# A change to a kernel

A Trainium2 kernel in raw Bass for eight cores. Each change is traced through the code before it is run; then its result is given, and at the end why.

## The inputs

From the reference program:

~~~python
kernel_name = 'mk_hybrid_d1_jaxref_1024_0c121e'
~~~

The reference program's inputs, by name, type and shape, before any split over the cores:

~~~text
L0_attn_a_x: float32 [8, 4096, 1024]
L0_attn_a_Wq: float32 [2048, 1024]
L0_attn_a_Wkv_down: float32 [64, 1024]
L0_attn_a_Wk_up: float32 [2048, 64]
L0_attn_a_Wv_up: float32 [2048, 64]
L0_attn_a_Wo: float32 [1024, 2048]
L0_attn_b_W_A: float32 [1024, 1024]
L0_attn_b_W_B: float32 [1024, 1024]
L0_attn_b_W_C: float32 [1024, 1024]
L0_ffn_signatures_raw: float32 [64, 1024]
L0_ffn_knot_values: float32 [8]
L0_ffn_temperature: float32 [1]
L0_ffn_compress_w1: float32 [1024, 256]
L0_ffn_compress_b1: float32 [256]
L0_ffn_compress_w2: float32 [256, 2]
L0_ffn_compress_b2: float32 [2]
L0_ffn_spline_w1: float32 [64, 2, 16]
L0_ffn_spline_b1: float32 [64, 16]
L0_ffn_spline_w2: float32 [64, 16, 1]
L0_ffn_spline_b2: float32 [64, 1]
L0_ffn_directions: float32 [64, 1024]
L0_ffn_norm_gamma: float32 [1024]
L0_ffn_norm_beta: float32 [1024]
L0_ffn_output_scale: float32 [1]
~~~

## The kernel

This version passes the check below. Parts that the changes do not touch are left out, as marked.

~~~python
import numpy as np
from contextlib import ExitStack
import concourse.bass as bass
import concourse.mybir as mybir
from concourse.bass_utils import run_bass_kernel_spmd
F32 = mybir.dt.float32
BF16 = mybir.dt.bfloat16
AF = mybir.ActivationFunctionType
ALU = mybir.AluOpType
AX = mybir.AxisListType
T = 4096
D = 1024
NH = 8
HD = 256
KVR = 64
# ... lines 16 to 22 stand in the diff
    "sp_u1 sp_u2 sp_us sp_uu sq_a sq_p sq_v st_a st_p t1_ld t3_a t3_p tc_a th_a tr_a tr_p wb_ld "
    "wk_ld wo_p wo_w wq_a wq_ld0 wq_ld1 wq_ld2 wq_ld3 wq_p wv_ld x2_v xb_a xb_p xn_ld0 xn_ld1 xn_ld2 "
    "xn_ld3 xn_ld4 xn_ld5 xn_ld6 y_v z_v "
).split()
def build_nc():
    nc = bass.Bass("TRN2", target_bir_lowering=False)
    I = {}
    def inp(name, shape, dt=F32):
        I[name] = nc.dram_tensor(name, shape, dt, kind="ExternalInput").ap()
    inp("x", [T, D])
    inp("wq", [NH * HD, D]); inp("wkvT", [128, 8 * 128])
    inp("wku", [128, 16 * KVR]); inp("wvu", [128, 16 * KVR])
    inp("woT", [NH * HD, D])
    inp("wa", [D, D]); inp("waT", [D, D])
    inp("wb", [D, D]); inp("wbT", [D, D])
    inp("wc", [D, D]); inp("wcT", [D, D])
    inp("sraw", [64, D]); inp("knots", [1, 8]); inp("temp", [1, 1])
    inp("cw1", [128, 8 * 256]); inp("cb1c", [128, 2]); inp("cw2", [256, 2])
    inp("cb2", [128, 4]); inp("spl", [64, 65]); inp("dirs", [64, D])
    inp("gam", [128, D]); inp("bet", [128, D]); inp("osc", [1, 1])
    inp("idn", [128, 128]); inp("onesr", [1, 128]); inp("w8", [128, 8])
    inp("ind8", [64, 8]); inp("cj", [128, 8])
    xout = nc.dram_tensor("xout", [T, D], F32, kind="ExternalOutput").ap()
    xres = nc.dram_tensor("xres", [T, D], F32, kind="Internal").ap()
    def dscr(name, shape, dt):
        return nc.dram_tensor(name, shape, dt, kind="Internal").ap()
    m16_d = dscr("m16_d", [D, D], BF16)
    m32_d = dscr("m32_d", [D, D], BF16)
    m64_d = dscr("m64_d", [D, D], BF16)
    m128_d = dscr("m128_d", [D, D], BF16)
    m256_d = dscr("m256_d", [D, D], BF16)
    with ExitStack() as stack:
        def sbt(name, shape, dt=F32):
            return stack.enter_context(nc.sbuf_tensor(name, shape, dt))
        def pst(name, shape, dt=F32):
            return stack.enter_context(nc.psum_tensor(name, shape, dt))
        idn_b = sbt("idn_b", [128, 128], BF16)
        onesr_f = sbt("onesr_f", [1, 128])
        w8_f = sbt("w8_f", [128, 8])
        cj_t = sbt("cj_t", [128, 8])
        dkn = sbt("dkn", [128, 8])
        itemp = sbt("itemp", [128, 1])
        oscb = sbt("oscb", [128, 1])
        thsc = sbt("thsc", [128, 1])
        cb1_c = sbt("cb1_c", [128, 2])
        cb2_t = sbt("cb2_t", [128, 4])
        sigsT = sbt("sigsT", [128, 8 * 72], BF16)
        spl_b = sbt("spl_b", [64, 65], BF16)
        cw2_b = sbt("cw2_b", [128, 2 * 2], BF16)
        srow = sbt("srow", [1, 32])
        isig = sbt("isig", [128, 8])
        isg2 = isig[:, 6:7]
        isg4 = isig[:, 7:8]
        uf = [sbt(f"uf{w}", [128, 8]) for w in range(3)]
        spv = sbt("spv", [128, 16])
        negC = sbt("negC", [128, 32])
        lmx = sbt("lmx", [128, 16])
        epsv = sbt("epsv", [128, 1])
        halfv = sbt("halfv", [128, 2])
        mhalfv = sbt("mhalfv", [128, 2])
        onesq = sbt("onesq", [128, 128])
        ind2 = sbt("ind2", [128, 2], BF16)
        mxb = sbt("mxb", [128, 40], BF16)
        mcol = sbt("mcol", [128, 1])
        mdg = sbt("mdg", [128, 40])
        bn6 = sbt("bn6", [128, 48])
        mvb = sbt("mvb", [128, 64])
        mvv = mvb.rearrange("p (i s) -> p i s", s=2)
        rsd = sbt("rsd", [128, 32])
        nbs = sbt("nbs", [128, 32])
        s1A, ssA, m2A, veA, rsA, nbA = [sbt(f"lnA{i}", [128, 2]) for i in range(6)]
        s1B, ssB, m2B, veB, rsB, muB = [sbt(f"lnB{i}", [128, 2]) for i in range(6)]
        s1C, ssC, m2C, veC, rsC, nbC = [sbt(f"lnC{i}", [128, 2]) for i in range(6)]
        cps = sbt("cps", [128, 4])
        cpt = sbt("cpt", [128, 4])
        tcl = sbt("tcl", [128, 16])
        tcc = sbt("tcc", [128, 16])
        sga = isig[:, 4:5]
        sba = isig[:, 5:6]
        gts = sbt("gts", [128, 16])
# ... lines 103 to 123 left out
        S = {n: stack.enter_context(nc.semaphore(n)) for n in SEMS}
# ... lines 125 to 129 left out
        xnv = f8(xn)
# ... lines 131 to 166 left out
        def dve_setup(v, part):
            sv = S["set_v"]
            if part == 0:
                v.wait_ge(S["cst_sp"], 16 * N_CST_SP)
                v.tensor_tensor(srow[0:1, 16:23], srow[0:1, 1:8], srow[0:1, 0:7], ALU.subtract).then_inc(sv, 1)
                v.tensor_scalar_add(srow[0:1, 26:27], srow[0:1, 8:9], 1e-6).then_inc(sv, 1)
                v.wait_ge(sv, 2)
                v.reciprocal(srow[0:1, 24:25], srow[0:1, 26:27]).then_inc(sv, 1)
                v.tensor_copy(srow[0:1, 23:24], srow[0:1, 0:1]).then_inc(sv, 1)
                v.tensor_copy(srow[0:1, 25:26], srow[0:1, 9:10]).then_inc(sv, 1)
                sraw = SUF[0:64, 3072:4096]
                v.tensor_single_scalar(SUF[0:64, 0:D], sraw, 0.3, ALU.is_gt).then_inc(sv, 1)
                v.tensor_single_scalar(SUF[0:64, 1024:2048], sraw, -0.3, ALU.is_lt).then_inc(sv, 1)
                v.wait_ge(sv, 7)
                v.tensor_tensor(SUF[0:64, 2048:3072], SUF[0:64, 0:D], SUF[0:64, 1024:2048],
                                ALU.subtract).then_inc(sv, 1)
            elif part == 1:
                v.wait_ge(S["set_p"], 1)
                v.tensor_copy(dkn[:, 0:8], psB[:, 1536:1544]).then_inc(sv, 1)
                v.tensor_copy(itemp[:], psB[:, 1544:1545]).then_inc(sv, 1)
                v.tensor_copy(oscb[:], psB[:, 1545:1546]).then_inc(sv, 1)
                v.wait_ge(sv, 10)
                v.tensor_scalar_mul(thsc[:], itemp[:], 0.5).then_inc(sv, 1)
            elif part == 2:
                v.wait_ge(sv, 8)
                v.wait_ge(S["set_p"], 2)
                v.tensor_single_scalar(SUF[0:8, 0:D], psB[0:8, 0:1024], 0.0, ALU.is_gt).then_inc(sv, 1)
                v.tensor_single_scalar(SUF[0:8, 1024:2048], psB[0:8, 0:1024], 0.0, ALU.is_lt).then_inc(sv, 1)
                v.wait_ge(sv, 14)
                v.wait_ge(S["set_g"], 1)
                v.tensor_tensor(SUF[0:8, 2048:3072], SUF[0:8, 0:D], SUF[0:8, 1024:2048],
                                ALU.subtract).then_inc(sv, 1)
            else:
                v.wait_ge(S["set_p"], 3)
                v.tensor_copy(sigsT[:], psB_b[:, 3072:3648]).then_inc(sv, 1)
# ... lines 202 to 223 left out
        SET_V = {-1: 0, 1: 1, 2: 2, 4: 3}
# ... lines 225 to 238 left out
        wkn = BIG2[:, 14336:15360]
        SQB = SCR.bitcast(BF16)[:, 10240:12288]
        def XT(i):
            z = i % NXB
            return SCR[:, z * 1024:(z + 1) * 1024] if z < 5 else SCB.bitcast(F32)[:, (z - 3) * 1024:(z - 2) * 1024]
        def XNT(i):
            return SCB[:, (i % 4) * 1024:(i % 4 + 1) * 1024]
        def sqb(n):
            return SQB[:, (n % NSQ) * 512:(n % NSQ + 1) * 512]
        def TP(i):
            return psA_b[:, (i % 2) * 1024:(i % 2 + 1) * 1024]
        def pr_bank(g):
            return psA[:, 1024 + (g % 2) * 512:1536 + (g % 2) * 512]
        def pr_dst(nb, c):
            if c == 0:
                return latT[:, nb * 512:(nb + 1) * 512]
            return qTp[:, (4 * nb + c - 1) * 512:(4 * nb + c) * 512]
        def sp_front(y):
            for i in range(NT):
                if i >= NXB:
                    y.wait_ge(S["l1_ap"], i - NXB + 1)
                y.dma_start(out=XT(i), in_=I["x"][i * 128:(i + 1) * 128, :]).then_inc(S[f"xn_ld{i % NXB}"], 16)
                if i == 3:
                    sp_setup(y)
        def pool_front_loads(g):
            g.dma_start(out=idn_b[:], in_=I["idn"]).then_inc(S["id_ld"], 16)
            g.dma_start(out=wkn, in_=I["wku"]).then_inc(S["wk_ld"], 16)
            for q in range(4):
                g.dma_start(out=WQN[:, q * 4096:(q + 1) * 4096].rearrange("p (c n) -> p c n", c=4),
                            in_=I["wq"].rearrange("(c p) n -> p c n", p=128)[:, q * 4:(q + 1) * 4, :]
                            ).then_inc(S[f"wq_ld{q}"], 16)
            g.dma_start(out=WKVB, in_=I["wkvT"]).then_inc(S["kv_ld"], 16)
            pool_setup_loads(g)
            g.dma_start(out=wvn, in_=I["wvu"]).then_inc(S["wv_ld"], 16)
        def pool_front(g):
            for n in range(40):
                nb, c = divmod(n, 5)
                wait_pr_free(g, n)
                if n >= NSQ:
                    g.wait_ge(S["bd_p"], n - NSQ + 1)
                sl = pr_dst(nb, c)
                g.tensor_tensor(sqb(n), sl, sl, ALU.mult).then_inc(S["bd_g"], 1)
            g.wait_ge(S["pr_p"], 40)
            g.memset(ub[0], 0.03125).then_inc(S["sp_i"], 1)
            g.memset(ub[1], 0.03125).then_inc(S["sp_i"], 1)
            g.dma_start(out=f8(WN[0]), in_=dram8(I["wa"])).then_inc(S["sn_ld0"], 16)
            g.wait_ge(S["l1_ap"], 32)
            g.wait_ge(S["l1_tp"], 32)
            g.wait_ge(S["bd_p"], 40)
            for d in range(2):
                g.dma_start(out=f8(WOH[d]), in_=I["woT"].rearrange("(c p) n -> p c n", p=128)[:, d * 8:(d + 1) * 8, :]
                            ).then_inc(S["wo_w"], 16)
            g.dma_start(out=f8(WN[1]), in_=dram8(I["waT"])).then_inc(S["t1_ld"], 16)
            g.dma_start(out=f8(WN[2]), in_=dram8(I["wb"])).then_inc(S["sn_ld1"], 16)
        def dve_stats(v, i):
            v.wait_ge(S[f"xn_ld{i % NXB}"], 16 * (i // NXB + 1))
            for hh in range(2):
                ins = v.bn_stats(bn6[:, (i % 4) * 12 + hh * 6:(i % 4) * 12 + hh * 6 + 6],
                                 XT(i)[:, hh * 512:(hh + 1) * 512])
            ins.then_inc(S["l1_b"], 1)
            v.wait_ge(S["l1_b"], i + 1)
            v.bn_aggr(mvb[:, 2 * i:2 * i + 2],
                      bn6[:, (i % 4) * 12:(i % 4) * 12 + 12].rearrange("p (a s) -> p a s", a=2)
                      ).then_inc(S["l1_st"], 1)
        def dve_nbias(v, j):
            v.wait_ge(S["l1_r"], 2 * j + 2)
            v.scalar_tensor_tensor(nbs[:, 2 * j:2 * j + 2], mvv[:, 2 * j:2 * j + 2, 0], -1.0,
                                   rsd[:, 2 * j:2 * j + 2], ALU.mult, ALU.mult).then_inc(S["l1_nb"], 1)
        def act_rstd(s, j):
            r = rsd[:, 2 * j:2 * j + 2]
            s.wait_ge(S["l1_st"], 2 * j + 2)
            s.activation(r, mvv[:, 2 * j:2 * j + 2, 1], AF.Ln, bias=epsv[:]).then_inc(S["l1_r"], 1)
            s.wait_ge(S["l1_r"], 2 * j + 1)
            s.activation(r, r, AF.Exp, scale=-0.5).then_inc(S["l1_r"], 1)
        def act_apply(s, i):
            s.wait_ge(S["l1_nb"], i // 2 + 1)
            if i >= 4:
                s.wait_ge(S["l1_tp"], i - 3)
            s.activation(XNT(i), XT(i), AF.Identity, scale=rsd[:, i:i + 1], bias=nbs[:, i:i + 1]).then_inc(S["l1_ap"], 1)
        def act_tev(s, i):
# ... lines 319 to 330 stand in the diff
        def wq_bank(h):
            return psB[:, 1536:2048] if h % 2 else psB[:, 512:1024]
        def pe_wqp(t, h):
            if h == 0:
                t.wait_ge(S["wk_ld"], 16)
                t.wait_ge(S["set_v"], 16)
            if h % 2 == 0:
                t.wait_ge(S[f"wq_ld{h // 2}"], 16)
            if h >= 2:
                t.wait_ge(S["wq_a"], h - 1)
            for mc in range(8):
                for dc in range(2):
                    c = 2 * h + dc
                    ins = t.matmul(wq_bank(h)[:, mc * 64:(mc + 1) * 64],
                                   WQN[:, c * 1024 + mc * 128:c * 1024 + (mc + 1) * 128],
                                   wkn[:, c * 64:(c + 1) * 64], start=(dc == 0), stop=(dc == 1))
            ins.then_inc(S["wq_p"], 1)
        def act_wqp(s, h):
            s.wait_ge(S["wq_p"], h + 1)
            s.copy(WQPv[:, :, h * 64:(h + 1) * 64],
                   wq_bank(h).rearrange("p (c m) -> p c m", c=8)).then_inc(S["wq_a"], 1)
        def wait_pr_free(e, g):
            nb, c = divmod(g, 5)
            if c in (0, 2, 4):
                e.wait_ge(S["pr_v"], 3 * nb + c // 2 + 1)
            else:
                e.wait_ge(S["pr_a"], 2 * nb + (c + 1) // 2)
        def pe_proj(t, nb, c):
            g = 5 * nb + c
            if g == 0:
# ... lines 361 to 367 stand in the diff
                w = WKVB[:, kc * 128:(kc + 1) * 128] if c == 0 else WQP[:, kc * 512 + (c - 1) * 128:kc * 512 + c * 128]
                ins = t.matmul(pr_bank(g), w, xn[:, kc * T + nb * 512:kc * T + (nb + 1) * 512],
                               start=(kc == 0), stop=(kc == 7))
            ins.then_inc(S["pr_p"], 1)
        def pe_lat(t, nb):
            t.wait_ge(S["pr_v"], 3 * nb + 1)
            if nb:
                t.wait_ge(S["lt_v"], nb)
            for k in range(4):
                o = nb * 512 + k * 128
                ins = t.transpose(psB_b[:, 2048 + k * 64:2112 + k * 64], latT[0:64, o:o + 128], idn_b[0:64, 0:64])
            ins.then_inc(S["lt_p"], 1)
        Q2 = psB[:, 0:320]
        def pe_bound(t, n):
            if n == 0:
                t.wait_ge(S["cn_g"], 9)
            t.wait_ge(S["bd_g"], n + 1)
            for k in range(4):
                ins = t.matmul(Q2[:, n * 8 + k * 2:n * 8 + k * 2 + 2], sqb(n)[:, k * 128:(k + 1) * 128], ind2[:],
                               start=True, stop=True)
            ins.then_inc(S["bd_p"], 1)
        def pe_max(t):
            t.wait_ge(S["bd_v"], 1)
            t.transpose(psB_b[0:40, 2304:2432], mxb[:], idn_b[:]).then_inc(S["bd_t"], 1)
            t.wait_ge(S["bd_v"], 3)
            t.matmul(psB[:, 512:552], onesq[0:40, :], mdg[0:40, :], start=True, stop=True).then_inc(S["bd_t"], 1)
        def dve_max(v):
            v.wait_ge(S["bd_p"], 40)
            v.reduce_max(mxb[:], Q2.rearrange("p (n k) -> p n k", k=8), axis=AX.X).then_inc(S["bd_v"], 1)
            v.wait_ge(S["bd_t"], 1)
            v.reduce_max(mcol[0:40, :], psB_b[0:40, 2304:2432], axis=AX.X).then_inc(S["bd_v"], 1)
            v.wait_ge(S["bd_v"], 2)
            v.tensor_scalar(mdg[0:40, :], idn_b[0:40, 0:40], mcol[0:40, :], None, ALU.mult).then_inc(S["bd_v"], 1)
            m5 = psB[:, 512:552].rearrange("p (b c) -> p b c", c=5)
            v.wait_ge(S["bd_t"], 2)
            v.reduce_max(lmx[:, 0:1], m5[:, :, 0], axis=AX.X).then_inc(S["bd_v"], 1)
            v.wait_ge(S["bd_v"], 4)
            v.tensor_scalar(negC.rearrange("p (b c) -> p b c", c=4), m5[:, :, 1:5], lmx[:, 0:1], None,
                            ALU.mult).then_inc(S["bd_v"], 1)
            v.wait_ge(S["bd_r"], 2)
            v.tensor_scalar(negC[:], negC[:], -0.0625 * 1.01, -1.0, ALU.mult, ALU.add).then_inc(S["bd_v"], 1)
        def dve_pev(v, nb, c):
            g = 5 * nb + c
            v.wait_ge(S["pr_p"], g + 1)
            v.tensor_copy(pr_dst(nb, c), pr_bank(g)).then_inc(S["pr_v"], 1)
        def dve_lat(v, nb):
            v.wait_ge(S["lt_p"], nb + 1)
            if nb == 0:
                v.wait_ge(S["cn_g"], 9)
            v.tensor_copy(LAv[:, 4 * nb:4 * nb + 4, 64:128],
                          psB_b[:, 2048:2304].rearrange("p (k c) -> p k c", k=4)).then_inc(S["lt_v"], 1)
        def act_pev(s, nb, c):
            g = 5 * nb + c
            s.wait_ge(S["pr_p"], g + 1)
            s.copy(pr_dst(nb, c), pr_bank(g)).then_inc(S["pr_a"], 1)
        def pe_front(t):
            for j in range(NSTEP):
                if j in SET_P:
                    pe_setup(t, SET_P[j])
                if j < 16:
                    pe_tr(t, 2 * j)
                for h in WQ_STEP.get(j, ()):
                    pe_wqp(t, h)
                nb = PROJ.get(j)
                if nb is not None:
                    pe_proj(t, nb, 0)
                    pe_proj(t, nb, 1)
                    if nb:
                        pe_bound(t, 5 * nb - 2)
                    pe_lat(t, nb)
                if j < 16:
                    pe_tr(t, 2 * j + 1)
                if nb is not None:
                    if nb:
                        pe_bound(t, 5 * nb - 1)
                    pe_proj(t, nb, 2)
                    pe_bound(t, 5 * nb)
                    pe_proj(t, nb, 3)
                    pe_bound(t, 5 * nb + 1)
                    pe_proj(t, nb, 4)
                    pe_bound(t, 5 * nb + 2)
            pe_bound(t, 38)
            pe_bound(t, 39)
        def dve_front(v):
            for j in range(-2, NSTEP):
                if 0 <= j + 1 < 16:
                    dve_nbias(v, j + 1)
                if j + 2 < 16:
                    dve_stats(v, 2 * j + 4)
# ... lines 457 to 470 stand in the diff
                if 0 <= j < 16:
                    act_tev(s, 2 * j)
                if 0 <= j + 1 < 16:
                    act_apply(s, 2 * j + 2)
                for h in WQ_STEP.get(j, ()):
                    act_wqp(s, h)
# ... lines 477 to 484 stand in the diff
                    act_rstd(s, j + 2)
                if nb is not None:
                    act_pev(s, nb, 3)
        NKT = T // 128
        NST = 32
        NTL = NST * NKT
        NIT = 11
        NOV = 10
        WN = [BIG1[:, w * 8192:(w + 1) * 8192] for w in range(3)]
        WSP = [WN[0], WN[2], WN[2]]
        WOH = [SCR.bitcast(BF16)[:, 0:8192], SCB[:, 0:8192]]
        PT = BIG1[:, 24576:28672]
        VB = BIG1[:, 28672:29696]
        JK = [BIG1[:, 29696:30720], WA[:, 10240:11264]]
        ub = [BIG1[:, 30720:31744], BIG1[:, 31744:32768], WA[:, 15360:16384]]
        OC = SCR[:, 4096:5120]
        ORC = SCR[:, 5120:6144]
        FB = psB[:, 1024:2048]
        FB_b = psB_b[:, 2048:4096]
        SLOTS_SP = [(k, w) for w in range(3) for k in range(NIT)]
        NSLOT = len(SLOTS_SP)
        A_AT, A_STEP = 20, 22
        SIG_AT = 252
        BC_AT = [264 + 31 * k for k in range(NIT)] + [626 + 30 * k for k in range(NIT)]
        XP = [WN[0], WN[1], SCR.bitcast(BF16)[:, 0:8192], SCB[:, 0:8192]]
        NLEV = 8
        NUNIT = 24 * NLEV - 8
        POW_ST = {3: m16_d, 4: m32_d, 5: m64_d, 6: m128_d, 7: m256_d}
        def item_tiles(kind, a):
            if kind in "gn":
                return 1
            return 2 if kind == "v" or (kind == "u" and a % 24 >= 16) else 4
        def items():
            out = []
            free, u, bc, g1, vo = 1, 0, 0, False, 0
            def put(n, kind, a, h=0):
                out.append((n, kind, a, h))
                return n + item_tiles(kind, a)
            sums = 0
            while u < NUNIT or bc < 2 * NIT or sums < NST:
                n = free
                k = (n - A_AT) // A_STEP
                if False:
                    free = put(n, "n", sums)
                    sums += 1
                elif n >= A_AT and k < NIT and ("s", k) not in [(i[1], i[2]) for i in out]:
                    free = put(put(n, "s", k, 0), "s", k, 1)
                elif n < SIG_AT:
                    if vo < 8 and k >= 2 and (n + 2 - A_AT - 1) // A_STEP == k:
                        free = put(n, "v", vo)
                        vo += 1
                    elif u < 24 and vo == 8 and (n + 4 - A_AT - 1) // A_STEP == k:
                        free = put(n, "u", u)
                        u += 1
                    else:
                        free = n + 1
                elif not g1:
                    free = put(n, "g", 0)
                    g1 = True
                    if u >= 24:
                        free += 6
                elif bc < 2 * NIT and n >= BC_AT[bc]:
                    free = put(put(n, "s", NIT + bc, 0), "s", NIT + bc, 1)
                    bc += 1
                elif bc == NIT and ("g", 1) not in [(i[1], i[2]) for i in out] and n >= BC_AT[NIT - 1] + 16:
                    free = put(n, "g", 1)
                elif u < NUNIT:
                    if u % 24 == 0 and free == out[-1][0] + item_tiles(*out[-1][1:3]) and out[-1][1] == "u":
                        n += 2
                    free = put(n, "u", u)
                    u += 1
                else:
                    free = n + 1
                    sums = NST
            return out
        IT = items()
        NX = len(IT)
        X_OF = {i[1:]: x for x, i in enumerate(IT)}
        XU_LAST = X_OF["u", NUNIT - 1, 0]
        IT_OF = {i[0]: x for x, i in enumerate(IT)}
        E_OF = {i[0] + item_tiles(i[1], i[2]) + 1: x for x, i in enumerate(IT) if i[1] != "n"}
        V_AT = [IT[X_OF["s", i, 1]][0] + 5 for i in range(NSLOT)]
        D_OF = {V_AT[i] + 1 + c: (i, c) for i in range(NSLOT) if SLOTS_SP[i][0] < NIT - 1 for c in range(8)}
        U_OF = {V_AT[i] + (10 if SLOTS_SP[i][0] < NIT - 1 else 1): i for i in range(NSLOT)}
        G_OF = {IT[X_OF["g", w, 0]][0] + 5: w for w in range(2)}
        N_OF = {NKT * (s + 1) + 2 + 2 * j: (s, j) for s in range(NST) for j in range(10)}
        assert IT[-1][0] <= NTL + 8 and XU_LAST < NX
        def lev_in(l):
            return (XP[0], XP[1]) if l % 2 == 0 else (XP[2], XP[3])
        def lev_out(l):
            return (XP[2], XP[3]) if l % 2 == 0 else (XP[0], XP[1])
        def fb(x):
            return FB[:, (x % 2) * 512:(x % 2 + 1) * 512]
        def pe_item(t, x, q):
            kind, a, h = IT[x][1:]
            if q == 0 and x >= 2:
                t.wait_ge(S["fb_v"], x - 1)
            if kind == "v":
                hp, n = divmod(a, 2)
                hd, dc = divmod(q, 2)
                c = 2 * (2 * hp + hd) + dc
                if a == 0 and q == 0:
                    t.wait_ge(S["wo_w"], 32)
                    t.wait_ge(S["wv_ld"], 16)
                ins = t.matmul(fb(x)[hd * 64:(hd + 1) * 64, :], wvn[:, c * 64:(c + 1) * 64],
                               WOH[c // 8][:, c % 8 * 1024 + n * 512:c % 8 * 1024 + (n + 1) * 512],
                               start=(dc == 0), stop=(dc == 1))
                last = q == 3
            elif kind == "s":
                k, w = SLOTS_SP[a]
                if q == 0 and h == 0:
                    if k == 0:
                        t.wait_ge(S[f"sn_ld{w}"], 16)
                        t.wait_ge(S["sp_i"], w + 1)
                    else:
                        t.wait_ge(S[f"sp_u{w}"], k)
                ins = t.matmul(fb(x), ub[w][:, q * 128:(q + 1) * 128], WSP[w][:, q * 1024 + h * 512:q * 1024 + (h + 1) * 512],
                               start=(q == 0), stop=(q == 7))
                last = q == 7
            elif kind == "g":
                t.wait_ge(S["sp_uu"], a + 1)
                ins = t.matmul(fb(x)[:, 0:1], onesq[:], spv[:, 4 + a:5 + a], start=True, stop=True)
                last = True
            else:
                l, r = divmod(a, 24)
                if q == 0:
                    if a == 0:
                        t.wait_ge(S["t1_ld"], 16)
                    elif r == 0:
                        t.wait_ge(S["fb_v"], X_OF["u", a - 1, 0] + 1)
                if r < 16:
                    hh, mc = divmod(r, 8)
                    nat, tr = lev_in(l)
                    ins = t.matmul(fb(x), nat[:, q * 1024 + mc * 128:q * 1024 + (mc + 1) * 128],
                                   tr[:, q * 1024 + hh * 512:q * 1024 + (hh + 1) * 512], start=(q == 0), stop=(q == 7))
                else:
                    b = r - 16
                    ins = t.transpose(FB_b[:, (x % 2) * 1024 + q * 128:(x % 2) * 1024 + (q + 1) * 128],
                                      lev_out(l)[1][:, q * 1024 + b * 128:q * 1024 + (b + 1) * 128], idn_b[:])
                last = q == 7
            if last:
                ins.then_inc(S["fb_p"], 1)
            return last
        def pe_attn(t):
# ... lines 629 to 635 stand in the diff
                    t.wait_ge(S["at_e"], n - 1)
                for a in range(2):
                    ins = t.matmul(psA[:, (n % 2) * 1024 + a * 512:(n % 2) * 1024 + (a + 1) * 512],
                                   latT[a * 64:(a + 1) * 64, kt * 128:(kt + 1) * 128],
                                   qTp[a * 64:(a + 1) * 64, s * 512:(s + 1) * 512], start=True, stop=True)
                ins.then_inc(S["at_s"], 1)
            def emit_PV(n):
                s, kt = divmod(n, NKT)
                t.wait_ge(S["at_e"], n + 1)
                if kt == 0 and s:
                    t.wait_ge(S["at_oc"], s)
                p = PT[:, (n % 4) * 1024:(n % 4 + 1) * 1024]
                t.matmul(psB[:, 0:512], LAv[:, kt, 64:192], p[:, 0:512], start=(kt == 0), stop=(kt == NKT - 1))
                t.matmul(psB[:, 512:1024], LAv[:, kt, 0:128], p[:, 512:1024], start=(kt == 0),
                         stop=(kt == NKT - 1)).then_inc(S["at_pv"], 1)
            emit_QK(0)
            emit_QK(1)
            pe_max(t)
            x, q = None, 0
            for n in range(NTL + 12):
                if n + 2 < NTL:
                    emit_QK(n + 2)
                if n in IT_OF:
                    x, q = IT_OF[n], 0
                if x is not None:
                    for _ in range(4 if IT[x][1] == "u" and IT[x][2] % 24 >= 16 else 2):
                        if x is not None and pe_item(t, x, q):
                            x = None
                        q += 1
                if n < NTL:
                    emit_PV(n)
        def act_attn(s):
            s.wait_ge(S["bd_v"], 5)
            s.activation(negC[:], negC[:], AF.Ln, bias=epsv[:]).then_inc(S["bd_r"], 1)
            s.wait_ge(S["bd_r"], 1)
            s.activation(negC[:], negC[:], AF.Exp, scale=0.5).then_inc(S["bd_r"], 1)
            s.wait_ge(S["bd_v"], 6)
            s.wait_ge(S["pr_p"], 40)
            for n in range(NTL):
                s.wait_ge(S["at_s"], n + 1)
                if n >= 4:
                    s.wait_ge(S["at_pv"], n - 3)
                s.activation(PT[:, (n % 4) * 1024:(n % 4 + 1) * 1024], psA[:, (n % 2) * 1024:(n % 2 + 1) * 1024], AF.Exp,
                             bias=negC[:, n // NKT:n // NKT + 1], scale=0.0625).then_inc(S["at_e"], 1)
        def pool_attn(g):
            for i in range(NSLOT):
                k, w = SLOTS_SP[i]
                if k < NIT - 1:
                    g.wait_ge(S["sp_j"], jn(i) + 1)
                    g.tensor_tensor(spv[:, 8 + w:9 + w], spv[:, w:w + 1], mhalfv[:, 0:1], ALU.pow).then_inc(S["sp_rn"], 1)
                else:
                    if w == 0:
                        g.wait_ge(S["fb_p"], X_OF["v", 7, 0] + 1)
                        g.memset(ub[2], 0.03125).then_inc(S["sp_i"], 1)
                    if w == 1:
                        g.wait_ge(S["fb_p"], X_OF["s", i, 1] + 1)
                        g.wait_ge(S["sp_j"], jn(i))
                        g.dma_start(out=f8(WN[2]), in_=dram8(I["wc"])).then_inc(S["sn_ld2"], 16)
                    if w < 2:
                        g.wait_ge(S["fb_v"], X_OF["g", w, 0] + 1)
                        g.tensor_tensor(isig[:, w:w + 1], isig[:, w:w + 1], halfv[:, 0:1], ALU.pow).then_inc(S["sg_g"], 1)
            g.wait_ge(S["at_pv"], 16 * NKT)
            g.dma_start(out=f8(WBT), in_=dram8(I["wbT"])).then_inc(S["wb_ld"], 16)
            g.wait_ge(S["sp_j"], jn(NSLOT))
            g.dma_start(out=dirs_b, in_=I["dirs"]).then_inc(S["di_ld"], 16)
        def jn(n):
            return sum(9 if k < NIT - 1 else 1 for k, w in SLOTS_SP[:n])
        def rn_count(n):
            return sum(1 for k, w in SLOTS_SP[:n + 1] if k < NIT - 1)
        def dve_out(v, s):
            v.wait_ge(S["at_pv"], NKT * (s + 1))
            if s:
                v.wait_ge(S["at_ov"], NOV * s)
            v.tensor_copy(OC, psB[:, 0:1024]).then_inc(S["at_oc"], 1)
        def dve_norm(v, s, j):
            if j == 0:
                v.wait_ge(S["at_oc"], s + 1)
            if j < 8:
                a, c = j // 4, (j % 4) * 128
                v.reciprocal(ORC[a * 64:(a + 1) * 64, c:c + 128],
# ... lines 716 to 871 left out
        def sp_tail(y, app):
            src, dst = (I["x"], xres) if app == 0 else (xres, xout)
            def load(g):
                q = app * NG + g
                for t in range(2):
                    rs_prev(y, q, t)
                    if app == 0 and g >= 3:
                        y.wait_ge(S["lc_a"], 2 * (g - 3) + t + 1)
# ... lines 880 to 892 left out
            else:
                y.wait_ge(S["lc_a"], 2 * NG)
                y.wait_ge(S["ks_p"], 3)
# ... lines 896 to 961 left out
        def pe_tr2(t, app, g):
            q = app * NG + g
            for a in range(2):
                t.wait_ge(S["la_a"], 2 * q + a + 1)
# ... lines 966 to 1023 left out
        def act_apply_a(s, app, g):
            q = app * NG + g
            s.wait_ge(S["la_v"], 4 * q + 4)
            for a in range(2):
# ... lines 1028 to 1031 left out
                s.activation(xnt(q, a), rs_tile(q, a), AF.Identity, scale=rsA[:, a:a + 1],
                             bias=nbA[:, a:a + 1]).then_inc(S["la_a"], 1)
# ... lines 1034 to 1044 left out
        def pool_beta(g, app, gg):
            q = app * NG + gg
            for a in range(2):
                g.wait_ge(S["la_a"], 2 * q + a + 1)
# ... lines 1049 to 1055 left out
        def dve_x2(v, app, g, a):
# ... lines 1057 to 1059 left out
            if q and a == 0:
                v.wait_ge(S["la_v"], 4 * q)
# ... lines 1062 to 1064 left out
        def dve_lna(v, app, g):
# ... lines 1066 to 1068 left out
            if q:
                v.wait_ge(S["la_a"], 2 * q)
            dve_ln(v, "la_v", 4 * q, s1A, ssA, m2A, veA)
        def dve_nba(v, app, g):
            q = app * NG + g
            v.wait_ge(S["la_g"], q + 1)
            v.scalar_tensor_tensor(nbA[:], s1A[:], -1.0 / D, rsA[:], ALU.mult, ALU.mult).then_inc(S["la_v"], 1)
# ... lines 1076 to 1182 left out
        def dve_y(v, app, g, a):
            q = app * NG + g
            if a == 0:
                v.wait_ge(S["m_v"], 8 * (q + 1))
                if q:
                    v.wait_ge(S["lb_v"], 4 * q)
# ... lines 1189 to 1192 left out
        def dve_lnb(v, app, g):
# ... lines 1194 to 1198 left out
            dve_ln(v, "lb_v", 4 * q, s1B, ssB, m2B, veB)
            v.tensor_scalar(muB[:], s1B[:], 1.0 / D, None, ALU.mult).then_inc(S["lb_v"], 1)
        def dve_z(v, app, g, a):
            q = app * NG + g
            n = 4 * q + 2 * a
            if a == 0:
                v.wait_ge(S["lb_v"], 4 * q + 4)
                if app == 0 and g:
                    v.wait_ge(S["lc_v"], 4 * g)
# ... lines 1208 to 1210 left out
            v.wait_ge(S["lb_g"], q + 1)
# ... lines 1212 to 1273 left out
        def pe_tr3(t, g):
            for a in range(2):
                t.wait_ge(S["lc_a"], 2 * g + a + 1)
# ... lines 1277 to 1319 left out
        def act_apply_c(s, g):
            s.wait_ge(S["lc_v"], 4 * g + 4)
            if g:
                s.wait_ge(S["t3_p"], 2 * g)
            for a in range(2):
                s.activation(X3N[:, a * 1024:(a + 1) * 1024], rs_tile(g, a), AF.Identity, scale=rsC[:, a:a + 1],
                             bias=nbC[:, a:a + 1]).then_inc(S["lc_a"], 1)
# ... lines 1327 to 1384 left out
        def dve_lnc(v, g):
            v.wait_ge(S["sq_a"], SQ_AT["c", g, 1] + 1)
            v.wait_ge(S["z_v"], 4 * g + 4)
            if g:
                v.wait_ge(S["lc_a"], 2 * g)
            dve_ln(v, "lc_v", 4 * g, s1C, ssC, m2C, veC)
        def dve_nbc(v, g):
            v.wait_ge(S["lc_g"], g + 1)
            v.scalar_tensor_tensor(nbC[:], s1C[:], -1.0 / D, rsC[:], ALU.mult, ALU.mult).then_inc(S["lc_v"], 1)
# ... lines 1394 to 1429 left out
        def pool_tail0(g):
# ... lines 1431 to 1434 left out
            for k in range(-1, NG + 2):
                if ok(k - 1):
                    pool_pow(g, "lb_v", 4 * (k - 1) + 3, rsB, veB, "lb_g")
                    pool_pow(g, "lc_v", 4 * (k - 1) + 3, rsC, veC, "lc_g")
                if ok(k + 1):
                    pool_pow(g, "la_v", 4 * (k + 1) + 3, rsA, veA, "la_g")
# ... lines 1441 to 1445 left out
        def pool_chunk(g):
# ... lines 1447 to 1450 left out
            g.wait_ge(S["lc_a"], 2 * NG)
# ... lines 1452 to 1458 left out
            g.wait_ge(S["ks_p"], 1)
            g.dma_start(out=f8(R_a), in_=dram8(m128_d)).then_inc(S["ks_ld3"], 16)
            g.wait_ge(S["ks_p"], 2)
            g.dma_start(out=f8(CT), in_=dram8(I["wcT"])).then_inc(S["ct_ld"], 16)
        def pe_chunk(t):
            for s in range(KSP):
# ... lines 1465 to 1474 left out
                else:
                    t.wait_ge(S["ks_v"], 5 * s)
# ... lines 1477 to 1482 left out
                ins.then_inc(S["ks_p"], 1)
            t.wait_ge(S["ks_ld4"], 16)
            for j in range(1, NSEQ + 1):
                if j == 1:
                    t.wait_ge(S["ks_v"], 5 * KSP)
# ... lines 1488 to 1495 left out
        def dve_chunk(v):
            for s in range(KSP):
# ... lines 1498 to 1501 left out
                if s:
                    v.wait_ge(S["ks_v"], 5 * s)
# ... lines 1504 to 1507 left out
                v.tensor_copy(dst[:, :, 1:1 + d], src[:, :, 1:1 + d]).then_inc(S["ks_v"], 1)
                v.wait_ge(S["ks_p"], s + 1)
                for c in range(4):
                    v.tensor_tensor(dst[:, 2 * c:2 * c + 2, 1 + d:257], p8[:, 2 * c:2 * c + 2, 0:256 - d],
                                    src[:, 2 * c:2 * c + 2, 1 + d:257], ALU.add).then_inc(S["ks_v"], 1)
            for j in range(1, NSEQ + 1):
                v.wait_ge(S["sq_p"], j)
                if j == 1:
                    v.wait_ge(S["ks_v"], 5 * KSP)
# ... lines 1517 to 1637 left out
        def pool_tail1(g):
            for k in range(-2, NG + 1):
                if ok(k - 1):
                    pool_pow(g, "lb_v", 4 * (NG + k - 1) + 3, rsB, veB, "lb_g")
                if ok(k + 1):
                    pool_pow(g, "la_v", 4 * (NG + k + 1) + 3, rsA, veA, "la_g")
# ... lines 1644 to 1735 left out
~~~

## The check

Each version is built for the chip and then run in the instruction-level simulator with its race detector on. The run must end, and the outputs must be finite and agree with the reference within bounds. A version can fail by a data race, a semaphore race, a deadlock, NaN or inf, wrong values, a read of memory that it has not written, or a refusal by the build. The simulator fills memory that was never written with NaN and refuses most reads of bytes that still belong to an earlier tile. The race detector takes semaphore waits and drains, with what follows from them, as order. Queue order serves between TensorE's matmuls and transposes, except in the row-tile case below; on another engine it does not order a compute instruction's write after an earlier compute instruction's read, whatever the distance. It also counts as data races, when nothing orders them, two engines on one PSUM bank and 32-partition quadrant, reads included; two matmuls from different row tiles of one tiling mode into one bank and quadrant; and two Pool instructions in which different Q7 cores both read or both write the same 16 partitions, the cores being counted from each operand's start partition. A wait on an engine's compute instruction covers its earlier compute instructions. Most reads of SBUF or PSUM bytes last written under another tensor's name are refused, padding included.

## Change 1, to the kernel above

~~~diff
--- before.py
+++ after.py
@@ -16,7 +16,7 @@
 SEMS = (
     "ar_ld at_e at_oc at_ov at_pv at_s bd_g bd_p bd_r bd_t bd_v cn_g cp_p cp_v cst_pool cst_sp ct_ld "
     "cw_ld cw_p di_ld di_p fb_p fb_v gb_ld ge_a h0_g id_ld isq_v ks_ld0 ks_ld1 ks_ld2 ks_ld3 ks_ld4 "
-    "ks_p ks_v kv_ld l1_ap l1_b l1_nb l1_r l1_st l1_te l1_tp la_a la_g la_v lb_g lb_v lc_a lc_g lc_v "
+    "ks_p ks_v kv_ld l1_ap l1_b l1_nb l1_r l1_st l1_te l1_tp l1_tv la_a la_g la_v lb_g lb_v lc_a lc_g lc_v "
     "lt_p lt_v m_v oh_p oh_v oo_v p1_a p1_p pm_p pr_a pr_p pr_v pw_st rs_be0 rs_be1 rs_be2 rs_be3 "
     "rs_be4 rs_be5 rs_ld0 rs_ld1 rs_ld2 rs_ld3 rs_ld4 rs_ld5 rs_st0 rs_st1 rs_st2 rs_st3 rs_st4 "
     "rs_st5 rt_v sc_p sc_v set_g set_p set_v sg_g sg_v sn_ld0 sn_ld1 sn_ld2 sp_i sp_j sp_rn sp_u0 "
@@ -319,12 +319,20 @@
             s.wait_ge(S["l1_tp"], i + 1)
             s.copy(xnv[:, :, i * 128:(i + 1) * 128],
                    TP(i).rearrange("p (f n) -> p f n", f=8)).then_inc(S["l1_te"], 1)
+        def wait_tev(e, i):
+            e.wait_ge(S["l1_te"], i // 2 + 1)
+            if i:
+                e.wait_ge(S["l1_tv"], (i + 1) // 2)
+        def dve_tev(v, i):
+            v.wait_ge(S["l1_tp"], i + 1)
+            v.tensor_copy(xnv[:, :, i * 128:(i + 1) * 128],
+                          TP(i).rearrange("p (f n) -> p f n", f=8)).then_inc(S["l1_tv"], 1)
         def pe_tr(t, i):
             if i == 0:
                 t.wait_ge(S["id_ld"], 16)
             t.wait_ge(S["l1_ap"], i + 1)
             if i >= 2:
-                t.wait_ge(S["l1_te"], i - 1)
+                wait_tev(t, i - 2)
             for fc in range(8):
                 ins = t.transpose(TP(i)[:, fc * 128:(fc + 1) * 128], XNT(i)[:, fc * 128:(fc + 1) * 128], idn_b[:])
             ins.then_inc(S["l1_tp"], 1)
@@ -361,7 +369,7 @@
                 t.wait_ge(S["wq_a"], 8)
                 t.wait_ge(S["kv_ld"], 16)
             if c == 0:
-                t.wait_ge(S["l1_te"], 4 * nb + 4)
+                wait_tev(t, 4 * nb + 3)
             if g >= 2:
                 wait_pr_free(t, g - 2)
             for kc in range(8):
@@ -457,14 +465,16 @@
                 nb = PROJ.get(j)
                 if nb is not None:
                     dve_pev(v, nb, 0)
+                if j in SET_V:
+                    dve_setup(v, SET_V[j])
+                if 0 <= j < 16:
+                    dve_tev(v, 2 * j + 1)
                 if j + 2 < 16:
                     dve_stats(v, 2 * j + 5)
                 if nb is not None:
                     dve_lat(v, nb)
                     dve_pev(v, nb, 2)
                     dve_pev(v, nb, 4)
-                if j in SET_V:
-                    dve_setup(v, SET_V[j])
         def act_front(s):
             s.wait_ge(S["cn_g"], 9)
             for j in range(-2, NSTEP):
@@ -477,8 +487,6 @@
                 nb = PROJ.get(j)
                 if nb is not None:
                     act_pev(s, nb, 1)
-                if 0 <= j < 16:
-                    act_tev(s, 2 * j + 1)
                 if 0 <= j + 1 < 16:
                     act_apply(s, 2 * j + 3)
                 if j + 2 < 16:
@@ -629,7 +637,7 @@
             t.wait_ge(S["pr_v"], 24)
             t.wait_ge(S["pr_a"], 16)
             t.wait_ge(S["lt_v"], 8)
-            t.wait_ge(S["l1_te"], 32)
+            wait_tev(t, 31)
             def emit_QK(n):
                 s, kt = divmod(n, NKT)
                 if n >= 2:
~~~

### Trace

1. The diff, hunk by hunk.
 - `SEMS`: adds `l1_tv`.
 - New `wait_tev` and `dve_tev`. `dve_tev` reads `TP(i)` (`psA_b`) and writes `xnv` columns `i*128`.
 - `pe_tr`: `l1_te >= i-1` becomes `wait_tev(t, i - 2)`.
 - `pe_proj`, c == 0: `l1_te >= 4*nb+4` becomes `wait_tev(t, 4 * nb + 3)`.
 - `dve_front`: `dve_setup` moves ahead of the second `dve_stats`, and `dve_tev(v, 2*j+1)` follows it.
 - `act_front`: `act_tev(s, 2*j+1)` goes.
 - `pe_attn`: `l1_te >= 32` becomes `wait_tev(t, 31)`.

2. Semaphore arithmetic. ACT now increments `l1_te` only for even tiles, 16 in all; DVE increments `l1_tv` for odd tiles, 16 in all. `wait_tev` waits `l1_te >= i//2+1` and, for i > 0, `l1_tv >= (i+1)//2`.
 - i=0: te 1, which is tile 0.
 - i=1: te 1, tv 1.
 - i=14: te 8 (tiles 0..14 even), tv 7 (odd tiles to 13).
 - i=31: te 16, tv 16.
 Each value is exactly "all tiles up to i evacuated". Each semaphore has one incrementing engine, so no other increment can satisfy a wait. No printed line still waits `l1_te` above 16. The gaps cannot be checked here.

3. Operand legality. `TP(i)` is 1024 bf16, 2 KiB: bank 0 for even tiles, bank 1 for odd. VectorE may read PSUM in any dtype, and the output is SBUF bf16. The views are those the ACT copy used, and the transposes wrote all eight 128-column blocks, so nothing unwritten is read. One more semaphore is a small addition against the 256 on the core, of which some are reserved.

4. Can PE and DVE meet in bank 1? `pe_tr(3)` waits `wait_tev(1)`: tv 1, so `dve_tev(1)` is complete. A middle trip, `pe_tr(17)`, waits tv 8, covering tile 15. The last, `pe_tr(31)`, waits tv 15, covering tile 29. DVE in turn waits `l1_tp >= i+1`, posted by the last of the eight transposes. ACT now uses only bank 0 of this pair. The Trainium skill's PSUM page makes bank and quadrant the unit of collision, so ACT on bank 0 beside DVE on bank 1 is clean. `pr_bank` occupies banks 2 and 3.

5. After the front, `emit_QK(0)` overwrites psA banks 0 and 1. `wait_tev(t, 31)` precedes it with te 16 and tv 16, so both readers have finished.

6. Are the reads and later overwrites of `xn` covered? `pe_proj(0,0)` reads tiles 0..3 and waits te 2, tv 2. nb=7 reads tiles 28..31 and waits te 16, tv 16. Later projections of the same nb follow on PE. Pool's `WN[0]` load waits `pr_p >= 40`, after PE's wait for all tiles; if that space overlaps `xn`, the DVE writes are ordered through PE.

7. Waits lost with the ACT block: `l1_tp >= 2j+2`. `act_apply(2j+3)` writes slot `(2j+3)%4`, last read by the transpose of tile 2j-1. It has its own wait `l1_tp >= i-3 = 2j`, meaning tiles 0..2j-1 are transposed. The lost wait is not needed for XNT.

8. Does the DVE queue deadlock early on? At j=-2, stats 0 and 1 run; ACT does `rstd(0)`. At j=-1, DVE does nbias 0, stats 2, setup part 0, stats 3. Part 0 needs `cst_sp`; SP issues its setup after load i=3 with no wait on these first seven loads. At j=0, DVE does nbias 1 and stats 4, then `dve_tev(1)` waits `l1_tp >= 2`. PE needs `l1_ap` 1 and 2, which ACT supplies in its step -1 from nbias 0. No cycle is met there.

9. A projection step, generally. Before `pe_tr(2j+1)` PE runs `pe_proj(nb,0)`, `pe_proj(nb,1)`, a bound and `pe_lat`. `pe_lat` waits `pr_v >= 3nb+1`, from `dve_pev(nb,0)`, which precedes `dve_tev`. It also waits `lt_v >= nb`, from an earlier step. `pe_proj(nb,0)` needs `pr_a` for c=3 of nb-1; `pe_proj(nb,1)` needs `pr_v = 3nb`, posted before. The bound needs Pool's square of n=5nb-2, freed by ACT's c=3 copy of nb-1. PE therefore reaches the transpose without needing `dve_lat` or the later `dve_pev` of this step.

10. ACT in that loop: `act_rstd(j+2)` needs `l1_st >= 2j+6`, so `dve_stats(2j+5)`, now behind `dve_tev(2j+1)`. That transpose needs `l1_ap >= 2j+2`, from ACT's previous step, and `wait_tev(2j-1)`, also previous. The next DVE step's nbias j+2 needs that rstd, which follows. The chain always runs backward in time. At j=15 no stats or nbias remain, and `dve_tev(31)` needs only tile 31's transpose.

11. The setup move. `pe_wqp(0)` waits `set_v >= 16`, posted by part 3 at DVE j=4, and stands before `pe_tr(2j+1)` in its step. Were setup still at the end, `dve_tev(9)` could block part 3 if that wait lies in step 4; placed first, part 3 precedes `dve_tev(9)`. Could `pe_wqp(0)` lie in step 3? The old ACT copy of tile 7 would then have blocked `rstd(5)`, so nbias 5, so part 3; the passing code excludes it.

12. The reverse: part p waits `set_p`, posted by `pe_setup` in some step k. With DVE held in step j before `dve_tev(2j+1)`, PE can still finish step j and enter step j+1, where `pe_setup` comes first. Only k >= j+2 would close a cycle. `SET_P` is left out, so no such placement is shown.

13. DVE neighbours. `dve_stats` reuses `bn6` slots every four tiles; `dve_nbias` waits `l1_r`, behind ACT's wait on `l1_st`, before them, and that order is unchanged. Part 3 reads psB, while `dve_tev` writes only `xn`, so the new neighbours share no bytes.

14. Weighing. The riskiest access is DVE's read of bank 1 against the transposes of tile i+2, closed by `wait_tev(t, i - 2)`. The remaining doubt is the unseen `SET_P` placement and any unseen `l1_te` wait. The printed lines forecast a pass.

Verdict before the run: it passes the check (chance of passing: 87 in 100).

### Result

The version passed the check. It also gave the right result on a Trainium2 chip.

## Why change 1 passed

A near version deadlocked:

~~~text
DeadlockException: Deadlock detected!
simulate(): machine quiescent with 5 timeline(s) still parked — deadlock:
  Core 0: DVE waits for PE, PE waits for DVE.
  Core 0: DVE is stuck at I-23183 (EventSemaphore, just before kernel.py:328): l1_tp (Sem142) is 9 and must be >= 10. PE I-210 (Matmult, kernel.py:337) would add 1, but comes 44 instructions after I-166, where PE is stuck; 22 more instructions would add to it.
  Core 0: PE is stuck at I-166 (EventSemaphore, just before kernel.py:352): set_v (Sem188) is 15 and must be >= 16. DVE I-23191 (TensorCopy, kernel.py:201) would add 1, but comes 8 instructions after I-23183, where DVE is stuck.
[cut]
~~~

From that version to this one:

~~~diff
--- before.py
+++ after.py
@@ -466,4 +466,6 @@
                 if nb is not None:
                     dve_pev(v, nb, 0)
+                if j in SET_V:
+                    dve_setup(v, SET_V[j])
                 if 0 <= j < 16:
                     dve_tev(v, 2 * j + 1)
@@ -474,6 +476,4 @@
                     dve_pev(v, nb, 2)
                     dve_pev(v, nb, 4)
-                if j in SET_V:
-                    dve_setup(v, SET_V[j])
         def act_front(s):
             s.wait_ge(S["cn_g"], 9)
~~~

The place most likely to break was the queue order on DVE in step j = 4. `dve_tev(v, 9)` waits `l1_tp >= 10`, posted by `pe_tr(t, 9)`. On PE, `pe_wqp(t, 0)` comes earlier and waits `t.wait_ge(S["set_v"], 16)`. Recounting `dve_setup`, parts 0 to 3 add 8, 4, 3 and 1, so only part 3's `tensor_copy(sigsT[:], ...)` supplies the sixteenth, and `SET_V` places part 3 at j = 4.

The near version kept `dve_setup` after `dve_tev`. Its message shows that cycle: DVE stuck with `l1_tp` 9 needing 10, PE stuck with `set_v` 15 needing 16, and the supplying TensorCopy I-23191 eight instructions behind I-23183 on DVE. `l1_tp` 9 means tiles 0 to 8 were transposed, so PE was in step 4.

The passing version differs only in putting `if j in SET_V: dve_setup(v, SET_V[j])` before `dve_tev(v, 2 * j + 1)`, so `set_v` reaches 16 first. The deciding rule, from the code and the message: an in-order queue may not park on a wait ahead of the increment its supplier needs.

The data side holds too: `wait_tev(t, i - 2)` orders the reader of each `TP` bank, ACT for even tiles and DVE for odd ones, before that bank's next transpose.

The trace in hindsight. Step 11 decided it: it names `dve_tev(9)` blocking part 3 if `pe_wqp(0)` lies in step 4, exactly the near version's cycle. Step 12 is false at j = 4: with `pe_wqp(0)` in step 4, PE cannot finish that step while DVE is held in part 3, because its wait for `set_v` 16 needs part 3, so a `pe_setup` for part 3 in step 5 would already close a cycle. Recounted: tiles 0 to 31 give 16 + 16 evacuations, `pe_tr(17)` needs `l1_tv` 8, and `set_v` totals 16. Step 11 left the step of `pe_wqp(0)` conditional because `WQ_STEP` is not printed; the message settles it as 4. Step 12 rested on the left-out `SET_P`, step 2 on left-out `l1_te` waits, and steps 9 and 6 on left-out `PROJ` and buffer placement. The pass shows none of these stops this version or produces a reported race; the chip run also gave the right result.

To carry over. When work with a wait moves onto another engine's in-order queue, check for each such wait whether its supplier is itself parked on an increment that now stands later in that queue, including one-time setup increments.
